# A change to a kernel

A Trainium2 kernel in raw Bass. Each change is traced through the code before it is run; then its result is given, and at the end why.

## The inputs

The reference program's inputs, by name, type and shape:

~~~text
x: float32 [32, 128, 128]
cond_64: float32 [32, 64]
mask_BxS_bf1: bool [32, 128]
L0_cond_wt: float32 [8, 128]
L0_cond_wg: float32 [8, 64]
L0_cond_w_gate: float32 [8, 128, 64]
L0_cond_w_up: float32 [8, 128, 64]
L0_cond_w_down: float32 [8, 64, 128]
L0_cond_sw_gate: float32 [128, 128]
L0_cond_sw_up: float32 [128, 128]
L0_cond_sw_down: float32 [128, 128]
L0_attn_W_qkv: float32 [128, 384]
L0_attn_b_qkv: float32 [384]
L0_attn_ln_w: float32 [128]
L0_attn_ln_b: float32 [128]
L0_cond2_g_norm: float32 [128]
L0_cond2_Wq: float32 [128, 1024]
L0_cond2_Wkv: float32 [128, 128]
L0_cond2_q_scale: float32 [64]
L0_cond2_k_scale: float32 [64]
L0_cond2_null_attn_bias: float32 [16]
L0_cond2_w0: float32 [1, 128]
L0_cond2_b0: float32 [128]
L0_cond2_g0: float32 [128]
L0_cond2_w1: float32 [128, 128]
L0_cond2_b1: float32 [128]
L0_cond2_g1: float32 [128]
L0_cond2_w2: float32 [128, 16]
L0_cond2_b2: float32 [16]
L0_cond2_Wout: float32 [1024, 128]
L0_cond2_g_out: float32 [128]
L0_ffn_w1_w: float32 [512, 128]
L0_ffn_w1_s: float32 [512]
L0_ffn_w2_w: float32 [512, 128]
L0_ffn_w2_s: float32 [512]
L0_ffn_h1_w: float32 [512, 512]
L0_ffn_h1_s: float32 [512]
L0_ffn_h2_w: float32 [512, 512]
L0_ffn_h2_s: float32 [512]
L0_ffn_w3_w: float32 [128, 512]
L0_ffn_w3_s: float32 [128]
~~~

## The kernel

This version passes the check below. Parts that the changes do not touch are left out, as marked.

~~~python
import concourse.bass as bass
from concourse import mybir
from contextlib import ExitStack
B, S, D = 32, 128, 128
GB = 4
NG = B // GB
GT = GB * S
E, EM = 8, 64
NC_ = E * EM // 128
NX = NC_ + 1
HEADS, DH = 16, 64
NP = HEADS // 2
NK = S + 1
HID = 512
NO = HID // 128
SPAN = 32
LN_EPS = 1e-5
BIG = 1e30
SCALE = 8.0
ORDER = {
    "pe": """
        rw.0 sim.0 exp.0 sim.1 exp.1-2 sim.2 exp.3 sim.3 exp.4 down.0 PT.0 sim.4 zT.0 PT.1 sim.5 qkv.0 l1.0 PT.2
# ... lines 23 to 29 stand in the diff
        PT.4 ex.6 PT.5 ex.7 l2.2 PV.1 PT.6 l2.3 ex.8 PT.7 ex.9 PV.2 ex.10 l3.0 PV.3 PT.8 l3.1 ex.11 PT.9 l3.2-3
        xnT.0 PT.10 ex.12 q.0 PV.4 q.1 ex.13 PT.11 q.2 ex.14 q.3 PT.12 ex.15 q.4-7 PV.5 PT.13-15 kT.0 PV.6-7
    """,
    "dve": """
        rw.0 xl.0 ln3.0 rwl.0 sim.0 exp.0 sim.1 exp.1-2 max.0 sim.2 exp.3 max.1-2 inv.0 sim.3 exp.4 zT.0 inv.1
# ... lines 35 to 41 stand in the diff
        pn.8-9 bias.14 ln2.0 pn.10-11 bias.15 pn.12-14 bias+.0 kv.0 pn.15 bias+.1-3 qn.0-3
    """,
    "sp": """
        rw.0 l4.0 maskn.0
    """,
}
def parsed(text):
    items = []
    for item in text.split():
        step, ks = item.split(".")
        first, *last = ks.split("-")
# ... lines 53 to 59 stand in the diff
SHIFT = {"A": 1, "B": 0, "C": -1}
USES = {"rw": "M", "exp": "MMM", "down": "M", "qkv": "MMM", "scores": "M", "mix": "M", "xnT": "M",
        "kv": "M", "q": "M", "ssq": "", "kT": "M", "sim": "SS", "PT": "T", "PV": "T", "zT": "M",
        "l1": "MM", "l2": "M", "l3": "M", "l4": "M"}
BANKS = {"M": 3, "S": 2, "T": 2}
def uses(step, k):
    if step == "qs":
        return "S" if k == 0 else ""
    return "MM" if (step, k) == ("exp", NX - 1) else USES.get(step, "")
def stages_of(it):
    return [s for s in "ABC" if 0 <= it + SHIFT[s] < NG]
def bank_plan():
    last, plan = {}, {}
    for it in range(-1, NG + 1):
        active, turn, here = stages_of(it), {r: 0 for r in BANKS}, {}
        for step, k in ORDER["pe"]:
            for n, ring in enumerate(uses(step, k)):
                bank = (ring, turn[ring] % BANKS[ring])
                turn[ring] += 1
                if STAGE[step] not in active:
                    continue
                here[step, k, n] = (bank, last.get(bank), it)
                last[bank] = (step, k, n, it)
        plan[it] = {u: (bank, before and (*before[:3], it - before[3])) for u, (bank, before, _) in here.items()}
    return plan
PLAN = bank_plan()
def layer_kernel(nc, a, out):
# ... lines 87 to 89 left out
    with ctx:
        def sb(name, shape, dt=fp32):
            return ctx.enter_context(nc.sbuf_tensor("sb_" + name, shape, dt))
        def sem(name):
            return ctx.enter_context(nc.semaphore("s_" + name))
        class Signal:
            def __init__(self, name, per_group):
                self.sem, self.per = sem(name), per_group
            def at(self, g, n):
                return max(g * self.per + n, 0)
        xg, xh, xl = sb("xg", [128, GT]), sb("xh", [128, GT], f32r), sb("xl", [128, GT], f32r)
        xs = sb("xs", [128, GB, D])
        x1 = sb("x1", [128, 3, GB, D])
        wgu = [sb("wgu" + n, [128, 2, NX * 128], f32r) for n in "hl"]
        wd = sb("wd", [128, NX, D])
        wqkv, wq2, wkv2, w12 = ([sb(name + n, [128, size], f32r) for n in "hl"]
                                for name, size in (("wqkv", 3 * D), ("wq2", HEADS * DH), ("wkv2", 2 * DH), ("w12", 2 * HID)))
        wout = sb("wout", [128, NP, D])
        h1, h2, w3 = sb("h1", [128, NO, HID]), sb("h2", [128, NO, HID]), sb("w3", [128, NO, D])
        wt, wgT, condT = sb("wt", [128, E]), sb("wgT", [64, E]), sb("condT", [64, B])
        pw1, pw2, pb2 = sb("pw1", [128, 128]), sb("pw2", [128, HEADS]), sb("pb2", [HEADS, 1])
        NCOL = 4 * NO + 8
        cols = sb("cols", [128, NCOL])
        w1s, w2s, h1s, h2s = (cols[:, NO * i:NO * i + NO] for i in range(4))
        bq, bk, gnorm, gout, qsc, ksc, nkey, nval = (cols[:, 4 * NO + i:4 * NO + i + 1] for i in range(8))
        NROW = 9 * 128 + 2 * DH + HEADS
        rows = sb("rows", [128, NROW])
        lnw, lnb, bv, w3s, pw0, pb0, pg0, pb1, pg1 = (rows[:, 128 * i:128 * i + 128] for i in range(9))
        nkey_r, nval_r = rows[:, 1152:1152 + DH], rows[:, 1152 + DH:1152 + 2 * DH]
        nbias = rows[:, 1152 + 2 * DH:NROW]
# ... lines 120 to 126 stand in the diff
        mhalf = sb("mhalf", [128, 16])
        route = sb("route", [128, B * E])[:]
        rg = sb("rg", [128, GB * E])
        wTh, wTl = sb("wTh", [E, GT], f32r), sb("wTl", [E, GT], f32r)
        bias0 = sb("bias0", [128, HEADS, S])
        biasm = sb("biasm", [128, HEADS, NK])
        maskn = sb("maskn", [128, GB, S])
        gs = sb("gs", [128, 2, GT])
        hT = sb("hT", [128, NX, GT])
        yT, xnT = ([sb(name + n, [128, GT], f32r) for n in "hl"] for name in ("yT", "xnT"))
        qT, kT = hT[:, 0], hT[:, 1]
        v1, st = (gs[:, n].rearrange("p (b d) -> p b d", b=GB) for n in range(2))
        sq = hT[:, 0:2]
        ksq = hT[:, 2, 0:GB * DH].rearrange("p (b d) -> p b d", b=GB)
        kd = hT[:, 2].rearrange("p (b n d) -> p b n d", b=GB, n=2)
        kv, n1 = (hT[:, n].rearrange("p (b d) -> p b d", b=GB) for n in (3, 4))
        bs = sb("bs", [128, 3, GB, 6])
        mv = sb("mv", [128, 3, GB, 2])
        ve = sb("ve", [128, 3, GB])
        idle = sb("idle", [128, 1])
        rstd = sb("rstd", [128, 3, GB])
        qs = sb("qs", [128, NP, GT])
        vs = sb("vs", [128, GB, DH])
        ss, rk = sb("ss", [128, GB]), sb("rk", [128, GB])
        qss, rq = sb("qss", [128, GB * HEADS]), sb("rq", [128, GB * HEADS])
        kbd = sb("kbd", [128, GB, 2, NK])
        sm = sb("sm", [128, HEADS, NK])
        nmx, den, rden = sb("nmx", [128, HEADS]), sb("den", [128, HEADS]), sb("rden", [128, HEADS])
        pT, oT = sb("pT", [128, HEADS, S]), sb("oT", [128, NP, S])
# ... lines 156 to 158 left out
        xT = qs[:].rearrange("p c t -> p (c t)")
# ... lines 160 to 163 left out
        prev = hB[0:HEADS, 2, 0:2 * S]
        cg = hB[0:64, 3, 0:B * E]
        r1 = [hB[:, 1, 64 + B * i:64 + B * (i + 1)] for i in range(6)]
        turned_bias = sm[:, :, 0:S]
# ... lines 168 to 182 left out
        toeplitz = nc.dram_tensor("toeplitz", (HEADS, 2 * S), fp32, kind="Internal").ap()
# ... lines 184 to 187 left out
        pa, pd, pp, pg = sem("pro_act"), sem("pro_dve"), sem("pro_pe"), sem("pro_pool")
        x_loaded, xs_loaded = Signal("x_loaded", 16), Signal("xs_loaded", 16)
        xb_ready = Signal("xb_ready", 1)
        x1_in_b, x1_in_c = Signal("x1_in_b", 1), Signal("x1_in_c", 1)
        own_x = Signal("own_x", 4)
        rw_taken, rw_psum, rw_turned = Signal("rw_taken", 1), Signal("rw_psum", 1), Signal("rw_turned", 1)
        expert_psum = Signal("expert_psum", 3 * NX - 1)
        x_high, x_low, w_high, w_low = Signal("x_high", 1), Signal("x_low", 1), sem("w_high"), sem("w_low")
        rw_low = Signal("rw_low", 1)
        gate_copied = Signal("gate_copied", NX)
        leaked = Signal("leaked", NX)
        upped = Signal("upped", NC_)
        hidden = Signal("hidden", NX)
        parts_high, parts_low = {n: sem("high_" + n) for n in parts}, {n: sem("low_" + n) for n in parts}
        y_low, xn_low, z_low = Signal("y_low", 1), Signal("xn_low", 1), Signal("z_low", 1)
        y_psum, y_copied = Signal("y_psum", 1), Signal("y_copied", 1)
        qkv_psum, qk_copied, v_ready = Signal("qkv_psum", 3), Signal("qk_copied", 2), Signal("v_ready", 1)
        scores_psum, banded = Signal("scores_psum", 1), Signal("banded", 1)
        mix_psum = Signal("mix_psum", 1)
        mixed = Signal("mixed", 1)
        n2_ready, xn_psum, xn_copied = Signal("n2_ready", 1), Signal("xn_psum", 1), Signal("xn_copied", 1)
        ln_var = {s: Signal("var_" + s, n) for s, n in (("x", 2), ("z", 1))}
        ln_eps = {s: Signal("eps_" + s, n) for s, n in (("x", 2), ("z", 1))}
        ln_rstd = {s: Signal("rstd_" + s, n) for s, n in (("x", 2), ("z", 1))}
        kv_psum, kv_copied, v_shifted = Signal("kv_psum", 1), Signal("kv_copied", 1), Signal("v_shifted", 1)
# ... lines 213 to 219 stand in the diff
        pt_psum = Signal("pt_psum", GB * 4)
        pt_copied = Signal("pt_copied", GB * 4)
        rden_ready, p_normed = Signal("rden_ready", GB * 4), Signal("p_normed", GB * 4)
        pv_psum, ot_copied = Signal("pv_psum", GB * 2), Signal("ot_copied", GB * 2)
        z_psum, n3_ready = Signal("z_psum", GB * 2), Signal("n3_ready", 1)
        zT_psum, zT_copied = Signal("zT_psum", 1), Signal("zT_copied", 1)
        l1_psum, silued, l1_ready = Signal("l1_psum", 2 * NO), Signal("silued", NO), Signal("l1_ready", NO)
        l2_psum, l2_ready = Signal("l2_psum", NO), Signal("l2_ready", NO)
        l3_psum, l3_ready = Signal("l3_psum", NO), Signal("l3_ready", NO)
        l4_psum, scaled, out_ready = Signal("l4_psum", 1), Signal("scaled", 1), Signal("out_ready", 1)
        stored = sem("stored")
        DRAINED = {}
        for c in range(NX):
            DRAINED |= {("exp", c, 0): (gate_copied, c + 1), ("exp", c, 2): (hidden, c + 1),
                        ("exp", c, 1): (upped, c + 1) if c < NC_ else (hidden, c + 1)}
        DRAINED |= {("rw", 0, 0): (rw_low, 1), ("down", 0, 0): (y_low, 1),
                    ("qkv", 0, 0): (qk_copied, 1), ("qkv", 0, 1): (qk_copied, 2), ("qkv", 0, 2): (v_ready, 1), ("scores", 0, 0): (banded, 1), ("mix", 0, 0): (mixed, 1),
                    ("xnT", 0, 0): (xn_low, 1), ("kv", 0, 0): (kv_copied, 1), ("qs", 0, 0): (ssq_copied, 1),
                    ("kT", 0, 0): (kT_copied, 1), ("zT", 0, 0): (z_low, 1), ("l4", 0, 0): (scaled, 1)}
        DRAINED |= {("q", c, 0): (q_copied, c + 1) for c in range(NP)}
        DRAINED |= {("sim", p // 2, p % 2): (biased, p + 1) for p in range(GB * NP)}
        DRAINED |= {("PT", n, 0): (pt_copied, n + 1) for n in range(4 * GB)}
        DRAINED |= {("PV", n, 0): (ot_copied, n + 1) for n in range(2 * GB)}
        for o in range(NO):
            DRAINED |= {("l1", o, 0): (silued, o + 1), ("l1", o, 1): (l1_ready, o + 1),
                        ("l2", o, 0): (l2_ready, o + 1), ("l3", o, 0): (l3_ready, o + 1)}
        def bank(it, step, k, n=0):
            return banks[PLAN[it][step, k, n][0]]
        def drained_before(it, step, k, n=0):
# ... lines 249 to 252 left out
            return signal, (SHIFT[STAGE[before[0]]] - before[3]) * signal.per + count
        def iterations(order, steps):
            def body(it):
                for step, k in order:
                    if STAGE[step] in stages_of(it):
                        steps[step](it, it + SHIFT[STAGE[step]], k)
# ... lines 259 to 262 left out
        def _(sp):
# ... lines 264 to 281 left out
            sp.dma_start(turned_bias, bass.AP(tensor=toeplitz.tensor, offset=0,
                                        ap=[[1, 128], [2 * S, HEADS], [1, S]])).then_inc(s_toepl, 16)
# ... lines 284 to 304 left out
            iterations(ORDER["sp"], {"rw": load_x, "maskn": load_mask, "l4": store})
            sp.wait_ge(stored, 16 * NG)
        @block.gpsimd
        def _(pool):
            pool.memset(ident[:], 0.0)
# ... lines 310 to 317 left out
            pool.iota(pi[:], [[0, 1]], base=S - 1, channel_multiplier=-1).then_inc(const, 1)
            pool.wait_ge(const, 1)
            pool.affine_select(ident[:], ident[:], [[-1, 128]], ALU.not_equal, 1.0, base=0, channel_multiplier=1)
            pool.affine_select(flip, flip, [[1, 128]], ALU.not_equal, 1.0, base=1 - S, channel_multiplier=1)
# ... lines 322 to 325 left out
            for e in range(E):
                pool.memset(prank[:, e:e + 1], float(E - e))
# ... lines 328 to 331 left out
            def power(out_, var, base, add, gate):
                pool.wait_ge(pd, gate)
                pool.tensor_scalar(prs[:, 0:1], var, add, 1.0, ALU.add, ALU.mult).then_inc(pg, 1)
# ... lines 335 to 360 left out
            def q_norm(it, g, k):
                pool.wait_ge(ssq_copied.sem, ssq_copied.at(g, 1))
                cut = slice(k * HEADS, (k + 1) * HEADS)
                pool.tensor_tensor(rq[:, cut], qss[:, cut], mhalf[:], ALU.pow).then_inc(q_rnorm.sem, 1)
            def bias(it, g, j):
# ... lines 366 to 368 left out
                pool.tensor_tensor(biasm[:, heads, 1:NK], bias0[:, heads],
                                   maskn[:, j // 4].unsqueeze(1).broadcast_to([128, 4, S]), ALU.add)\
                    .then_inc(bias_ready.sem, 1)
            def p_norm(it, g, j):
                heads = slice(j % 4 * 4, j % 4 * 4 + 4)
                pool.wait_ge(rden_ready.sem, rden_ready.at(g, j + 1))
                pool.tensor_tensor(sm[:, heads, 1:NK], sm[:, heads, 1:NK],
                                   rden[:, heads].unsqueeze(2).broadcast_to([128, 4, S]), ALU.mult)\
                    .then_inc(p_normed.sem, 1)
            iterations(ORDER["pool"], {"xb": add_lnb, "ln1": ln1, "ln2": ln2, "kv": k_norm, "qn": q_norm,
# ... lines 379 to 381 left out
        def _(act):
            for n in range(2):
# ... lines 384 to 386 left out
                act.activation(ph[2], banks["S", 0][:, 0:128], ACT.Copy).then_inc(pa, 1)
            act.wait_ge(pp, 4)
            act.wait_ge(load["pb2"], 16)
            act.activation(prev[:, 0:S], banks["S", 1][0:HEADS, 0:S], ACT.Identity, bias=pb2[:]).then_inc(pa, 1)
# ... lines 391 to 403 left out
            def expert(it, g, c):
# ... lines 405 to 409 left out
                act.activation(gs[:, c % 2], bank(it, "exp", c, 0)[:], ACT.Copy).then_inc(gate_copied.sem, 1)
# ... lines 411 to 414 left out
            def rw_copy(it, g, k):
                act.wait_ge(rw_psum.sem, rw_psum.at(g, 1))
                act.wait_ge(expert_psum.sem, expert_psum.at(g, 0))
                act.activation(wTh[:], bank(it, "rw", 0)[0:E], ACT.Copy).then_inc(rw_turned.sem, 1)
            def y_copy(it, g, k):
                act.wait_ge(y_psum.sem, y_psum.at(g, 1))
                act.wait_ge(qkv_psum.sem, qkv_psum.at(g, 0))
                act.activation(yT[0][:], bank(it, "down", 0)[:], ACT.Copy).then_inc(y_copied.sem, 1)
            def qk(it, g, k):
                for n, (dst, b) in enumerate(((qT, bq), (kT, bk))):
                    act.wait_ge(qkv_psum.sem, qkv_psum.at(g, n + 1))
                    act.wait_ge(scores_psum.sem, scores_psum.at(g, 0))
                    act.activation(dst, bank(it, "qkv", 0, n)[:], ACT.Identity, bias=b).then_inc(qk_copied.sem, 1)
            def xn(it, g, k):
# ... lines 429 to 431 left out
                act.activation(xnT[0][:], bank(it, "xnT", 0)[:], ACT.Copy, scale=gnorm).then_inc(xn_copied.sem, 1)
            def q_tile(it, g, c):
                act.wait_ge(q_psum.sem, q_psum.at(g, c + 1))
                act.wait_ge(ssq_psum.sem, ssq_psum.at(g, max(c - 1, 0)))
                act.activation(sq[:, c % 2], bank(it, "q", c)[:], ACT.Square).then_inc(q_squared.sem, 1)
            def kT_copy(it, g, k):
                act.wait_ge(kT_psum.sem, kT_psum.at(g, 1))
                act.wait_ge(sim_psum.sem, sim_psum.at(g, 0))
                src = bank(it, "kT", 0)[:].rearrange("p (b s) -> p b s", b=GB)
# ... lines 441 to 443 left out
            def exp(it, g, j):
# ... lines 445 to 448 left out
            def pt_copy(it, g, j):
# ... lines 450 to 452 left out
                act.activation(pT[:, heads].rearrange("p h s -> p (h s)"), bank(it, "PT", j)[:], ACT.Copy)\
                    .then_inc(pt_copied.sem, 1)
            def ot_copy(it, g, n):
# ... lines 456 to 458 left out
                act.activation(oT[:, pairs].rearrange("p c s -> p (c s)"), bank(it, "PV", n)[:],
                               ACT.Identity, bias=nval).then_inc(ot_copied.sem, 1)
            def zT_copy(it, g, k):
                act.wait_ge(zT_psum.sem, zT_psum.at(g, 1))
                act.wait_ge(l1_psum.sem, l1_psum.at(g, 0))
                act.activation(zT[0][:], bank(it, "zT", 0)[:], ACT.Copy, scale=gout).then_inc(zT_copied.sem, 1)
            def silu(it, g, o):
                act.wait_ge(l1_psum.sem, l1_psum.at(g, 2 * o + 1))
                act.wait_ge(l1_ready.sem, l1_ready.at(g, max(o - 1, 0)))
                act.activation(al[:, o % 2], bank(it, "l1", o, 0)[:], ACT.Silu, scale=w1s[:, o:o + 1])\
                    .then_inc(silued.sem, 1)
            def gelu2(it, g, o):
                act.wait_ge(l2_psum.sem, l2_psum.at(g, o + 1))
                act.wait_ge(l3_psum.sem, l3_psum.at(g, 0))
                act.activation(hB[:, o], bank(it, "l2", o)[:], ACT.Gelu, scale=h1s[:, o:o + 1]).then_inc(l2_ready.sem, 1)
            def gelu3(it, g, o):
                act.wait_ge(l3_psum.sem, l3_psum.at(g, o + 1))
                act.wait_ge(l2_psum.sem, l2_psum.at(g, NO))
                act.activation(hA[:, o], bank(it, "l3", o)[:], ACT.Gelu, scale=h2s[:, o:o + 1]).then_inc(l3_ready.sem, 1)
            act.wait_ge(load["cols"], 16)
            iterations(ORDER["act"], {"xh": x_split, "rw": rw_copy, "exp": expert, "down": y_copy, "qkv": qk,
                                           "xnT": xn, "q": q_tile, "kT": kT_copy,
                             "ex": exp, "PT": pt_copy, "PV": ot_copy, "zT": zT_copy,
                             "l1": silu, "l2": gelu2, "l3": gelu3})
        @block.vector
        def _(dve):
            done = [0]
            def link(ins):
                done[0] += 1
                ins.then_inc(pd, 1)
                dve.wait_ge(pd, done[0])
            def te(t):
# ... lines 491 to 499 stand in the diff
            link(dve.scalar_tensor_tensor(ph[3], pw0, pos[:], pb0, ALU.mult, ALU.add))
            link(dve.bn_stats(pst[:], ph[3]))
            link(dve.bn_aggr(pmv[:], pst[:]))
            dve.wait_ge(load["condT"], 16)
            dve.wait_ge(load["wgT"], 16)
            link(dve.tensor_tensor(cg.rearrange("p (b e) -> p b e", e=E), condT[:].unsqueeze(2).broadcast_to([64, B, E]),
                                   wgT[:].unsqueeze(1).broadcast_to([64, B, E]), ALU.mult))
            dve.wait_ge(pg, 2)
            link(dve.tensor_scalar(ph[0], ph[3], pmv[:, 0:1], prs[:, 1:2], ALU.subtract, ALU.mult))
            link(dve.tensor_tensor(ph[0], ph[0], pg0, ALU.mult))
            dve.wait_ge(pp, 2)
            link(dve.tensor_tensor(ph[3], banks["S", 1][:, 0:128], pb1, ALU.add))
            link(dve.bn_stats(pst[:], ph[3]))
            link(dve.bn_aggr(pmv[:], pst[:]))
            dve.wait_ge(pg, 4)
            link(dve.tensor_scalar(ph[0], ph[3], pmv[:, 0:1], prs[:, 1:2], ALU.subtract, ALU.mult))
            link(dve.tensor_tensor(ph[0], ph[0], pg1, ALU.mult))
            link(dve.tensor_tensor(nks, nkey_r, nkey_r, ALU.mult))
            link(dve.tensor_reduce(nkr[:, 0:1], nks, AX, ALU.add))
            dve.wait_ge(load["cols"], 16)
            link(dve.tensor_scalar(nkr[:, 1:2], nkr[:, 0:1], 1e-24, None, ALU.max))
            link(dve.tensor_copy(nkr[:, 0:1], nkey))
            dve.wait_ge(pg, 5)
            for b in range(GB):
                for n in range(2):
                    half = slice(64 * n, 64 * n + 64)
                    ins = dve.tensor_scalar(kbd[half, b, n, 0:1], nkr[half, 0:1], nkr[half, 2:3], ksc[half],
                                            ALU.mult, ALU.mult)
# ... lines 528 to 532 left out
            link(dve.tensor_scalar(lgt, banks["M", 0][:, 0:B * E], 0.5, None, ALU.mult))
# ... lines 534 to 538 left out
            link(dve.tensor_tensor(te(rt[2]), te(rt[1]), over(r1[2]), ALU.mult))
            rank = prank[:].unsqueeze(1).broadcast_to([128, B, E])
            def pick(scores, top, onehot):
                link(dve.tensor_reduce(top, te(scores), AX, ALU.max))
                link(dve.tensor_tensor(te(rt[3]), te(scores), over(top), ALU.is_equal))
                link(dve.tensor_tensor(te(rt[3]), te(rt[3]), rank, ALU.mult))
# ... lines 545 to 547 left out
            link(dve.scalar_tensor_tensor(rt[5], rt[4], -4.0, rt[2], ALU.mult, ALU.add))
# ... lines 549 to 553 left out
            link(dve.tensor_tensor(route, route, rt[2], ALU.mult))
            link(dve.tensor_tensor(te(route), te(route), over(r1[1]), ALU.mult))
# ... lines 556 to 563 left out
            def low(dst, src, high, scale, signal):
                if scale is None:
                    dve.tensor_tensor(dst, src, high.bitcast(fp32), ALU.subtract).then_inc(signal.sem, 1)
                else:
                    dve.scalar_tensor_tensor(dst, src, scale, high.bitcast(fp32), ALU.mult, ALU.subtract)\
                        .then_inc(signal.sem, 1)
            def y_split(it, g, k):
                dve.wait_ge(y_copied.sem, y_copied.at(g, 1))
                dve.wait_ge(qkv_psum.sem, qkv_psum.at(g, 0))
                low(yT[1][:], bank(it, "down", 0)[:], yT[0][:], None, y_low)
            def xn_split(it, g, k):
# ... lines 575 to 577 left out
                low(xnT[1][:], bank(it, "xnT", 0)[:], xnT[0][:], gnorm, xn_low)
            def z_split(it, g, k):
                dve.wait_ge(zT_copied.sem, zT_copied.at(g, 1))
                dve.wait_ge(l1_psum.sem, l1_psum.at(g, 0))
                low(zT[1][:], bank(it, "zT", 0)[:], zT[0][:], gout, z_low)
            def expert(it, g, c):
# ... lines 584 to 586 left out
                dve.scalar_tensor_tensor(gs[:, c % 2], gs[:, c % 2], 0.01, gs[:, c % 2], ALU.mult, ALU.max)\
# ... lines 588 to 591 left out
                dve.wait_ge(ssq_psum.sem, ssq_psum.at(g, 0))
                dve.wait_ge(kT_psum.sem, kT_psum.at(g, 0))
                dve.wait_ge(xn_psum.sem, xn_psum.at(g, 0))
                if c < NC_:
                    dve.tensor_tensor(gs[:, c % 2], bank(it, "exp", c, 1)[:], gs[:, c % 2], ALU.mult)\
# ... lines 597 to 599 left out
                    dve.tensor_tensor(hT[:, c], bank(it, "exp", c, 2)[:], gs[:, c % 2], ALU.mult)\
                        .then_inc(hidden.sem, 1)
                else:
                    dve.tensor_tensor(hT[:, c], bank(it, "exp", c, 1)[:], gs[:, c % 2], ALU.mult)\
# ... lines 604 to 611 left out
            def rw_split(it, g, k):
                dve.wait_ge(rw_turned.sem, rw_turned.at(g, 1))
                dve.wait_ge(expert_psum.sem, expert_psum.at(g, 0))
                dve.tensor_tensor(wTl[:], bank(it, "rw", 0)[0:E], wTh[:].bitcast(fp32), ALU.subtract)\
                    .then_inc(rw_low.sem, 1)
            def values(it, g, k):
                dve.wait_ge(qkv_psum.sem, qkv_psum.at(g, 3))
                dve.wait_ge(mix_psum.sem, mix_psum.at(g, 0))
                dve.tensor_tensor(v1, bank(it, "qkv", 0, 2)[:].rearrange("p (b d) -> p b d", b=GB), row4(bv), ALU.add)\
                    .then_inc(v_ready.sem, 1)
            def banding(it, g, k):
                dve.wait_ge(scores_psum.sem, scores_psum.at(g, 1))
                dve.wait_ge(mix_psum.sem, mix_psum.at(g, 0))
                dve.tensor_tensor(st, bank(it, "scores", 0)[:].rearrange("p (b s) -> p b s", b=GB),
                                  band[:].unsqueeze(1).broadcast_to([128, GB, S]), ALU.mult).then_inc(banded.sem, 1)
# ... lines 627 to 635 left out
            def norm(dst, src, which, signal):
                for b in range(GB):
                    ins = dve.tensor_scalar(dst[:, b], src[:, b], mv[:, which, b, 0:1], rstd[:, which, b:b + 1],
                                            ALU.subtract, ALU.mult)
                ins.then_inc(signal.sem, 1)
            def mix_stats(it, g, k):
                dve.wait_ge(mix_psum.sem, mix_psum.at(g, 1))
                stats(bank(it, "mix", 0)[:].rearrange("p (b d) -> p b d", b=GB), 0, own_x, g, 0, ln_var["x"])
            def ln_1(it, g, k):
# ... lines 645 to 647 left out
                norm(n1, bank(it, "mix", 0)[:].rearrange("p (b d) -> p b d", b=GB), 0, mixed)
                dve.wait_ge(mixed.sem, mixed.at(g, 1))
                dve.tensor_tensor(n1, n1, row4(lnw), ALU.mult).then_inc(own_x.sem, 1)
# ... lines 651 to 660 left out
            def move_to_c(it, g, k):
# ... lines 662 to 668 left out
            def keys(it, g, k):
                dve.wait_ge(kv_psum.sem, kv_psum.at(g, 1))
                dve.tensor_copy(kv.rearrange("p b d -> p (b d)"), bank(it, "kv", 0)[:]).then_inc(kv_copied.sem, 1)
                dve.wait_ge(kv_copied.sem, kv_copied.at(g, 1))
                dve.tensor_tensor(ksq, kv[:, :, 0:DH], kv[:, :, 0:DH], ALU.mult).then_inc(own_k.sem, 1)
                dve.wait_ge(own_k.sem, own_k.at(g, 1))
                dve.tensor_reduce(ss[:], ksq, AX, ALU.add).then_inc(own_k.sem, 1)
                dve.wait_ge(own_k.sem, own_k.at(g, 2))
                dve.tensor_scalar(ss[:], ss[:], 1e-24, None, ALU.max).then_inc(k_squares.sem, 1)
            def values_shift(it, g, k):
                dve.wait_ge(kv_copied.sem, kv_copied.at(g, 1))
                dve.wait_ge(pv_psum.sem, pv_psum.at(g, 0))
                dve.tensor_tensor(vs[:], kv[:, :, DH:2 * DH], nval_r.unsqueeze(1).broadcast_to([128, GB, DH]), ALU.subtract)\
                    .then_inc(v_shifted.sem, 1)
            def q_copy(it, g, c):
                dve.wait_ge(q_squared.sem, q_squared.at(g, c + 1))
                dve.wait_ge(sim_psum.sem, sim_psum.at(g, 0))
                dve.tensor_scalar(qs[:, c], bank(it, "q", c)[:], qsc, None, ALU.mult).then_inc(q_copied.sem, 1)
            def mask_scores(it, g, k):
                dve.wait_ge(mask_loaded.sem, mask_loaded.at(g, 16))
                dve.wait_ge(bias_ready.sem, bias_ready.at(g, 0))
                dve.tensor_scalar(maskn[:], mask[:], -1.0, BIG, ALU.add, ALU.mult).then_inc(mask_row.sem, 1)
            def keys_normed(it, g, k):
                dve.wait_ge(k_rnorm.sem, k_rnorm.at(g, 1))
                dve.wait_ge(kT_psum.sem, kT_psum.at(g, 0))
                for n in range(2):
                    ins = dve.tensor_tensor(kd[:, :, n], kv[:, :, 0:DH], rk[:].unsqueeze(2).broadcast_to([128, GB, DH]),
                                            ALU.mult)
# ... lines 697 to 705 stand in the diff
                dve.wait_ge(bias_ready.sem, bias_ready.at(g, j + 1))
                dve.wait_ge(pt_psum.sem, pt_psum.at(g, j - 3))
                for m in range(2):
                    dve.wait_ge(sim_psum.sem, sim_psum.at(g, 2 * j + m + 1))
                    for n in range(2):
                        h = 4 * (j % 4) + 2 * m + n
                        ins = dve.scalar_tensor_tensor(sm[:, h], bank(it, "sim", j, m)[:, n * NK:(n + 1) * NK],
                                                       rq[:, k * HEADS + h:k * HEADS + h + 1], biasm[:, h],
                                                       ALU.mult, ALU.add)
                    ins.then_inc(biased.sem, 1)
            def maxima(it, g, j):
                heads = slice(j % 4 * 4, j % 4 * 4 + 4)
                dve.wait_ge(biased.sem, biased.at(g, 2 * j + 2))
                dve.tensor_reduce(nmx[:, heads], sm[:, heads], AX, ALU.max, negate=True).then_inc(max_ready.sem, 1)
            def sums_inverse(it, g, j):
                heads = slice(j % 4 * 4, j % 4 * 4 + 4)
                dve.wait_ge(exps.sem, exps.at(g, j + 1))
                dve.reciprocal(rden[:, heads], den[:, heads]).then_inc(rden_ready.sem, 1)
            z_rows = zbank[:].rearrange("p (b d) -> p b d", b=GB)
            def z_stats(it, g, k):
                dve.wait_ge(z_psum.sem, z_psum.at(g, 2 * GB))
                stats(z_rows, 2, own_z, g, 0, ln_var["z"])
            def ln_z(it, g, k):
                dve.wait_ge(ln_rstd["z"].sem, ln_rstd["z"].at(g, 1))
                dve.wait_ge(ln_var["z"].sem, ln_var["z"].at(g, 1))
                dve.wait_ge(zT_psum.sem, zT_psum.at(g, 0))
                norm(n3, z_rows, 2, n3_ready)
            def gated(it, g, o):
                dve.wait_ge(silued.sem, silued.at(g, o + 1))
                dve.wait_ge(l1_psum.sem, l1_psum.at(g, 2 * o + 2))
                dve.wait_ge(l4_psum.sem, l4_psum.at(g, 0))
                dve.scalar_tensor_tensor(hA[:, o], bank(it, "l1", o, 1)[:], w2s[:, o:o + 1], al[:, o % 2],
                                         ALU.mult, ALU.mult).then_inc(l1_ready.sem, 1)
            def result(it, g, k):
                dve.wait_ge(l4_psum.sem, l4_psum.at(g, 1))
                dve.wait_ge(stored, g * 16)
                dve.tensor_tensor(res[:], bank(it, "l4", 0)[:].rearrange("p (b d) -> p b d", b=GB), row4(w3s), ALU.mult)\
                    .then_inc(scaled.sem, 1)
                dve.wait_ge(scaled.sem, scaled.at(g, 1))
                dve.wait_ge(x1_in_c.sem, x1_in_c.at(g, 1))
# ... lines 746 to 752 stand in the diff
        @block.tensor
        def _(pe):
            pe.wait_ge(const, 3)
            pe.wait_ge(load["pw1"], 16)
            pe.wait_ge(load["pw2"], 16)
            for n in range(2):
                pe.wait_ge(pa, 1 + 2 * n)
                pe.transpose(banks["S", 0][:, 0:128], ph[1], ident[:]).then_inc(pp, 1)
                pe.wait_ge(pa, 2 + 2 * n)
                if n == 0:
                    pe.matmul(banks["S", 1][:, 0:128], ph[2], pw1[:], start=True, stop=True).then_inc(pp, 1)
                else:
                    pe.matmul(banks["S", 1][0:HEADS, 0:S], pw2[:], ph[2], start=True, stop=True).then_inc(pp, 1)
            pe.wait_ge(pd, 4)
            pe.wait_ge(load["wt"], 16)
            pe.wait_ge(load["xT"], 16)
            pe.matmul(banks["M", 0][:, 0:B * E], ones[:], cg, start=True, stop=True)
            for b in range(B):
                ins = pe.matmul(banks["M", 0][:, b * E:(b + 1) * E], xT[:, b * S:(b + 1) * S], wt[:],
                                start=False, stop=True, skip_group_check=True)
            ins.then_inc(pp, 1)
            pe.wait_ge(s_toepl, 16)
            for n in range(4):
                pe.matmul(banks["ST"[n // 2], n % 2][:], flip, turned_bias[:, 4 * n:4 * n + 4],
                          start=True, stop=True).then_inc(pp, 1)
            pe.wait_ge(pa, 10)
            def three(ps, w, x, start=True, stop=True):
                for n, (i, j) in enumerate(((0, 0), (0, 1), (1, 0))):
                    ins = pe.matmul(ps, w[i], x[j], start=start and n == 0, stop=stop and n == 2)
                return ins
            def free(it, step, k, n=0, *data):
                events = {signal: SHIFT[STAGE[step]] * signal.per + count for signal, count in data}
# ... lines 785 to 790 left out
                return bank(it, step, k, n)
# ... lines 792 to 798 left out
            def expert(it, g, c):
                cut = slice(c * 128, (c + 1) * 128)
                for n in range(2):
                    three(free(it, "exp", c, n, (x_low, 1))[:], [w[:, n, cut] for w in wgu], (xh[:], xl[:]))\
                        .then_inc(expert_psum.sem, 1)
                if c < NC_:
                    ps = free(it, "exp", c, 2, (rw_low, 1))
                    pe.matmul(ps[:], sel[:, c], wTh[:], start=True, stop=False)
                    pe.matmul(ps[:], sel[:, c], wTl[:], start=False, stop=True).then_inc(expert_psum.sem, 1)
            def rw_turn(it, g, k):
                ps = free(it, "rw", 0, 0, (rw_taken, 1))
                for b in range(GB):
                    ins = pe.transpose(ps[0:E, b * S:(b + 1) * S], rg[:, b * E:(b + 1) * E], ident[:])
                ins.then_inc(rw_psum.sem, 1)
            def down(it, g, k):
                weights("wd")
                ps = free(it, "down", 0, 0, (hidden, 1))
                for c in range(NX):
                    if c > 0:
                        pe.wait_ge(hidden.sem, hidden.at(g, c + 1))
                    ins = pe.matmul(ps[:], wd[:, c], hT[:, c], start=(c == 0), stop=(c == NX - 1))
                ins.then_inc(y_psum.sem, 1)
            def qkv(it, g, k):
                weights("wqkv")
                for n in range(2):
                    three(free(it, "qkv", 0, n, (y_low, 1))[:], [w[:, n * D:(n + 1) * D] for w in wqkv],
                          [y[:] for y in yT]).then_inc(qkv_psum.sem, 1)
                ps = free(it, "qkv", 0, 2)
                for b in range(GB):
                    ins = three(ps[:, b * D:(b + 1) * D], [y[:, b * S:(b + 1) * S] for y in yT],
                                [w[:, 2 * D:3 * D] for w in wqkv])
                ins.then_inc(qkv_psum.sem, 1)
            def scores(it, g, k):
                ps = free(it, "scores", 0, 0, (qk_copied, 2))
                for b in range(GB):
                    cut = slice(b * S, (b + 1) * S)
                    ins = pe.matmul(ps[:, cut], kT[:, cut], qT[:, cut], start=True, stop=True)
                ins.then_inc(scores_psum.sem, 1)
            def mix(it, g, k):
                ps = free(it, "mix", 0, 0, (v_ready, 1), (banded, 1))
                for b in range(GB):
                    ins = pe.matmul(ps[:, b * D:(b + 1) * D], st[:, b], v1[:, b], start=True, stop=True)
                ins.then_inc(mix_psum.sem, 1)
            def turn(it, step, src, ready, g, signal):
                ps = free(it, step, 0, 0, (ready, 1))
                for b in range(GB):
                    ins = pe.transpose(ps[:, b * S:(b + 1) * S], src(b), ident[:])
                ins.then_inc(signal.sem, 1)
            def xn_turn(it, g, k):
                turn(it, "xnT", lambda b: n1[:, b], n2_ready, g, xn_psum)
            def kv_proj(it, g, k):
                weights("wkv2")
                ps = free(it, "kv", 0, 0, (xn_low, 1))
                for b in range(GB):
                    ins = three(ps[:, b * 128:(b + 1) * 128], [x[:, b * S:(b + 1) * S] for x in xnT], [w[:] for w in wkv2])
                ins.then_inc(kv_psum.sem, 1)
            def q_proj(it, g, c):
                weights("wq2")
                three(free(it, "q", c, 0, (xn_low, 1))[:], [w[:, c * 128:(c + 1) * 128] for w in wq2], [x[:] for x in xnT])\
                    .then_inc(q_psum.sem, 1)
            def q_sum(it, g, c):
# ... lines 860 to 868 stand in the diff
                k = j // 4
                for m in range(2):
                    pe.matmul(free(it, "sim", j, m, (kT_copied, 1), (q_copied, NP))[:, 0:2 * NK],
                              qs[:, 2 * (j % 4) + m, k * S:(k + 1) * S], kbd[:, k].rearrange("p n s -> p (n s)"), start=True, stop=True).then_inc(sim_psum.sem, 1)
            def p_turn(it, g, j):
                ps = free(it, "PT", j, 0, (p_normed, j + 1))
                for h in range(4):
                    ins = pe.transpose(ps[:, h * S:(h + 1) * S], sm[:, j % 4 * 4 + h, 1:NK], ident[:])
                ins.then_inc(pt_psum.sem, 1)
            def pv(it, g, n):
                ps = free(it, "PV", n, 0, (v_shifted, 1), (pt_copied, 2 * n + 2))
                for odd in range(2):
                    ins = pe.matmul(ps[DH * odd:DH * (odd + 1)].rearrange("p (h s) -> p h s", h=4), vs[:, n // 2],
                                    pT[:, n % 2 * 8 + odd:n % 2 * 8 + 8:2], start=True, stop=True)
                ins.then_inc(pv_psum.sem, 1)
            def z_proj(it, g, n):
                weights("wout")
                if n == 0:
                    pe.wait_ge(n3_ready.sem, n3_ready.at(g, 0))
                pe.wait_ge(ot_copied.sem, ot_copied.at(g, n + 1))
                k = n // 2
                for c in range(n % 2 * 4, n % 2 * 4 + 4):
                    ins = pe.matmul(zbank[:, k * D:(k + 1) * D], oT[:, c], wout[:, c], start=(c == 0), stop=(c == NP - 1))
                ins.then_inc(z_psum.sem, 1)
            def z_turn(it, g, k):
                turn(it, "zT", lambda b: n3[:, b], n3_ready, g, zT_psum)
            def layer1(it, g, o):
                weights("w12")
                for n in range(2):
                    first = n * HID + o * 128
                    three(free(it, "l1", o, n, (z_low, 1))[:], [w[:, first:first + 128] for w in w12], [z[:] for z in zT])\
                        .then_inc(l1_psum.sem, 1)
            def layer(step, w, src, ready, signal):
                def part(it, g, o):
                    weights("h1", "h2")
                    ps = free(it, step, o, 0, (ready, 1 if o == 0 else NO))
                    for c in range(NO):
                        if o == 0 and c > 0:
                            pe.wait_ge(ready.sem, ready.at(g, c + 1))
                        ins = pe.matmul(ps[:], w[:, c, o * 128:(o + 1) * 128], src[:, c], start=(c == 0), stop=(c == NO - 1))
                    ins.then_inc(signal.sem, 1)
                return part
            def layer4(it, g, k):
                weights("w3")
                ps = free(it, "l4", 0, 0, (l3_ready, NO))
                for b in range(GB):
                    for c in range(NO):
                        ins = pe.matmul(ps[:, b * D:(b + 1) * D], hA[:, c, b * S:(b + 1) * S], w3[:, c],
                                        start=(c == 0), stop=(c == NO - 1))
# ... lines 918 to 924 stand in the diff
    import numpy as np
    import concourse.bacc as bacc
    from concourse.bass_utils import run_bass_kernel_spmd
    x, cond = np.asarray(inputs["x"]), np.asarray(inputs["cond_64"])
    i = {k: np.asarray(v) for k, v in inputs.items()}
    L = {k[3:]: v for k, v in i.items() if k.startswith("L0_")}
    def tiles(w):
        return w.reshape(-1, 128, w.shape[1]).transpose(1, 0, 2)
    def col(v):
        return v.reshape(-1, 128).T
    twice = lambda v: np.concatenate([v, v])
    wexp = lambda w, s: np.concatenate([w.transpose(1, 0, 2).reshape(D, E * EM), s], axis=1)
    arrays = {
        "x": x,
        "xT": x.reshape(B * S, D).T,
        "mask": i["mask_BxS_bf1"].reshape(B * S),
        "cols": np.concatenate(
            [col(L["ffn_w1_s"]), col(L["ffn_w2_s"]), col(L["ffn_h1_s"]), col(L["ffn_h2_s"]),
             col(L["attn_b_qkv"][0:D]), col(L["attn_b_qkv"][D:2 * D]), col(L["cond2_g_norm"]), col(L["cond2_g_out"]),
             col(twice(L["cond2_q_scale"])), col(twice(L["cond2_k_scale"])), col(twice(cond[0])), col(twice(cond[1]))],
            axis=1),
        "rows": np.concatenate(
            [L["attn_ln_w"], L["attn_ln_b"], L["attn_b_qkv"][2 * D:], L["ffn_w3_s"], L["cond2_w0"][0], L["cond2_b0"],
             L["cond2_g0"], L["cond2_b1"], L["cond2_g1"], cond[0], cond[1], L["cond2_null_attn_bias"]])[None],
        "wt": L["cond_wt"].T, "wgT": L["cond_wg"].T, "condT": cond.T,
# ... lines 950 to 961 left out
    out = nc.dram_tensor("out_y", (B, S, D), mybir.dt.float32, kind="ExternalOutput").ap()
# ... lines 963 to 965 left out
~~~

## The check

Each version is built for the chip and then run in the instruction-level simulator with its race detector on. The run must end, and the outputs must be finite and agree with the reference within bounds. A version can fail by a data race, a semaphore race, a deadlock, NaN or inf, wrong values, a read of memory that it has not written, or a refusal by the build. The simulator fills memory that was never written with NaN and refuses most reads of bytes that still belong to an earlier tile.

## Change 1, to the kernel above

~~~diff
--- before.py
+++ after.py
@@ -23,7 +23,7 @@
         sim.6 l1.1 PV.0 l1.2-3 l2.0 sim.7 PT.3 scores.0 l2.1 PT.4 sim.8 z.0 PT.5 l2.2 sim.9 l2.3 mix.0 PV.1 PT.6
         sim.10 l3.0 PT.7 sim.11 z.1 PV.2 sim.12 PV.3 PT.8 l3.1 z.2 PT.9 sim.13 l3.2-3 z.3 xnT.0 PT.10 sim.14
         PV.4 q.0-1 sim.15 PT.11 kv.0 qs.0 l4.0 qs.1 q.2-3 PT.12 q.4 qs.2 PV.5 qs.3 q.5 z.4 qs.4 q.6 qs.5 q.7
-        qs.6 PT.13 qs.7 PT.14 z.5 PT.15 kT.0 PV.6-7 z.6-7
+        qs.6 PT.13 qs.7 PT.14 z.5 qst.0 PT.15 kT.0 PV.6-7 z.6-7
     """,
     "act": """
         xh.0 rw.0 exp.0-4 ex.0-2 PT.0 down.0 zT.0 ex.3 PT.1 qkv.0 l1.0-1 PT.2 l1.2-3 ex.4-5 PT.3 PV.0 l2.0-1
@@ -35,7 +35,7 @@
         max.3 inv.2 sim.4 down.0 zl.0 inv.3 sim.5 move1.0 max.4 qkv.0 l1.0 max.5 l1.1-2 sim.6 l1.3 inv.4 move2.0
         max.6 sim.7 inv.5 scores.0 max.7 sim.8 max.8 inv.6 sim.9 inv.7 mix.0 max.9 sim.10 sim.11 inv.8 max.10
         inv.9 ln1.0 inv.10 sim.12 max.11 ln2.0 sim.13 max.12 xnT.0 inv.11 sim.14 max.13 q.0 sim.15 inv.12 max.14
-        q.1 kv.0 inv.13 max.15 l4.0 inv.14 maskn.0 q.2-3 inv.15 kT.0 q.4-7 ssq.0 vs.0
+        q.1 kv.0 inv.13 max.15 l4.0 inv.14 maskn.0 q.2-3 inv.15 kT.0 q.4-7 ssq.0 ssc.0 vs.0
     """,
     "pool": """
         zT.0 pn.0 bias.4 pn.1 bias.5 pn.2 bias.6 pn.3 bias.7-10 pn.4 bias.11 pn.5-7 bias.12 ln1.0 bias.13 xb.0
@@ -53,7 +53,7 @@
         items += [(step, k) for k in range(int(first), int(last[0] if last else first) + 1)]
     return items
 ORDER = {engine: parsed(text) for engine, text in ORDER.items()}
-STAGE = {s: "A" for s in ("rw", "exp", "down", "qkv", "scores", "mix", "xnT", "kv", "q", "qs", "ssq", "qn", "kT",
+STAGE = {s: "A" for s in ("rw", "exp", "down", "qkv", "scores", "mix", "xnT", "kv", "q", "qs", "qst", "ssq", "ssc", "qn", "kT",
                           "bias+", "maskn", "xb", "ln1", "ln2", "xh", "xl", "rwl", "vs")}
 STAGE |= {s: "B" for s in ("bias", "sim", "max", "ex", "inv", "pn", "PT", "PV", "z", "move2")}
 STAGE |= {s: "C" for s in ("ln3", "zT", "zl", "l1", "l2", "l3", "l4", "move1")}
@@ -120,7 +120,8 @@
         mask = sb("mask", [128, GB, S], u8)
         ident = sb("ident", [128, 128])
         band = sb("band", [128, 128])
-        halves = sb("halves", [128, 2])
+        heads2 = sb("heads2", [128, 64])
+        ssT = sb("ssT", [128, S])
         ones = sb("ones", [64, 128])
         sel = sb("sel", [E, NC_, 128], f32r)
         eps = sb("eps", [128, GB])
@@ -213,7 +214,8 @@
         k_squares, k_rnorm, k_normed = Signal("k_squares", 1), Signal("k_rnorm", 1), Signal("k_normed", 1)
         kT_psum, kT_copied = Signal("kT_psum", 1), Signal("kT_copied", 1)
         q_psum, q_squared, q_copied = Signal("q_psum", NP), Signal("q_squared", NP), Signal("q_copied", NP)
-        ssq_psum, ssq_copied, q_rnorm = Signal("ssq_psum", NP), Signal("ssq_copied", 1), Signal("q_rnorm", GB)
+        ssq_psum, ssq_scaled, q_rnorm = Signal("ssq_psum", NP), Signal("ssq_scaled", 1), Signal("q_rnorm", GB)
+        ssq_turned, ssq_copied = Signal("ssq_turned", 1), Signal("ssq_copied", 1)
         mask_row, bias_ready = Signal("mask_row", 1), Signal("bias_ready", 4 * GB)
         sim_psum, biased = Signal("sim_psum", GB * NP), Signal("biased", GB * NP)
         max_ready, exps = Signal("max_ready", GB * 4), Signal("exps", GB * 4)
@@ -491,9 +493,11 @@
                 return t.rearrange("p (b e) -> p b e", e=E)
             def over(t):
                 return t.unsqueeze(2).broadcast_to([128, B, E])
+            dve.memset(heads2[:, 0:30], 0.0)
+            dve.memset(heads2[:, 32:64], 0.0)
             for n in range(2):
                 for m in range(2):
-                    dve.memset(halves[64 * m:64 * m + 64, n:n + 1], float(n == m))
+                    dve.memset(heads2[64 * m:64 * m + 64, 30 + n:31 + n], float(n == m))
             dve.wait_ge(load["rows"], 16)
             dve.wait_ge(const, 3)
             dve.tensor_copy(sel[:].rearrange("e c m -> e (c m)"), sel_raw).then_inc(w_low, 1)
@@ -697,9 +701,15 @@
                 ins.then_inc(k_normed.sem, 1)
             def q_sums(it, g, k):
                 dve.wait_ge(ssq_psum.sem, ssq_psum.at(g, NP))
+                dve.wait_ge(ssq_turned.sem, ssq_turned.at(g, 0))
+                dve.tensor_scalar(ssT[:], bank(it, "qs", 0)[:, 0:S], 1.0 / SCALE ** 2, 1e-24 / SCALE ** 2,
+                                  ALU.mult, ALU.max).then_inc(ssq_scaled.sem, 1)
+            def q_sums_copy(it, g, k):
+                dve.wait_ge(ssq_turned.sem, ssq_turned.at(g, 1))
                 dve.wait_ge(biased.sem, biased.at(g, 0))
-                dve.tensor_scalar(qss[:], bank(it, "qs", 0)[:, 0:GB * HEADS], 1.0 / SCALE ** 2, 1e-24 / SCALE ** 2,
-                                  ALU.mult, ALU.max).then_inc(ssq_copied.sem, 1)
+                dve.tensor_copy(qss[:].rearrange("p (b h) -> p b h", b=GB),
+                                bank(it, "qs", 0)[:, S:2 * S].rearrange("p (b h) -> p b h", b=GB)[:, :, 0:HEADS])\
+                    .then_inc(ssq_copied.sem, 1)
             def score(it, g, j):
                 k = j // 4
                 dve.wait_ge(q_rnorm.sem, q_rnorm.at(g, k + 1))
@@ -746,7 +756,7 @@
                 dve.tensor_tensor(res[:], res[:], x1[:, 2], ALU.add).then_inc(out_ready.sem, 1)
             iterations(ORDER["dve"], {
                 "rw": rw_take, "exp": expert, "qkv": values, "scores": banding, "mix": mix_stats, "ln1": ln_1, "ln2": ln_2,
-                "kv": keys, "kT": keys_normed, "q": q_copy, "ssq": q_sums, "maskn": mask_scores, "move1": move_to_c,
+                "kv": keys, "kT": keys_normed, "q": q_copy, "ssq": q_sums, "ssc": q_sums_copy, "maskn": mask_scores, "move1": move_to_c,
                 "move2": move_to_b, "sim": score, "max": maxima, "inv": sums_inverse,
                 "xl": x_split, "vs": values_shift, "down": y_split, "xnT": xn_split, "zl": z_split, "rwl": rw_split,
                 "ln3": z_stats, "zT": ln_z, "l1": gated, "l4": result})
@@ -860,9 +870,13 @@
                 ps = free(it, "qs", 0) if c == 0 else bank(it, "qs", 0)
                 pe.wait_ge(q_squared.sem, q_squared.at(g, c + 1))
                 for b in range(GB):
-                    ins = pe.matmul(ps[:, b * HEADS + 2 * c:b * HEADS + 2 * c + 2], sq[:, c % 2, b * S:(b + 1) * S],
-                                    halves[:], start=True, stop=True)
+                    ins = pe.matmul(ps[32 * b:32 * b + 32, 0:S], heads2[:, 30 - 2 * c:62 - 2 * c],
+                                    sq[:, c % 2, b * S:(b + 1) * S], start=(c == 0), stop=(c == NP - 1),
+                                    skip_group_check=True)
                 ins.then_inc(ssq_psum.sem, 1)
+            def q_sums_turn(it, g, k):
+                pe.wait_ge(ssq_scaled.sem, ssq_scaled.at(g, 1))
+                pe.transpose(bank(it, "qs", 0)[:, S:2 * S], ssT[:], ident[:]).then_inc(ssq_turned.sem, 1)
             def k_turn(it, g, k):
                 turn(it, "kT", lambda b: kd[:, b].rearrange("p n d -> p (n d)"), k_normed, g, kT_psum)
             def sim(it, g, j):
@@ -918,7 +932,7 @@
                 ins.then_inc(l4_psum.sem, 1)
             iterations(ORDER["pe"], {
                 "rw": rw_turn, "exp": expert, "down": down, "qkv": qkv, "scores": scores, "mix": mix, "xnT": xn_turn,
-                "kv": kv_proj, "q": q_proj, "qs": q_sum, "kT": k_turn, "sim": sim, "PT": p_turn, "PV": pv,
+                "kv": kv_proj, "q": q_proj, "qs": q_sum, "qst": q_sums_turn, "kT": k_turn, "sim": sim, "PT": p_turn, "PV": pv,
                 "z": z_proj, "zT": z_turn, "l1": layer1, "l2": layer("l2", h1, hA, l1_ready, l2_psum),
                 "l3": layer("l3", h2, hB, l2_ready, l3_psum), "l4": layer4})
 def kernel(**inputs):
~~~

### Trace

1. The hunks, in the diff's order.
 - PE order: `qst.0` inserted between `z.5` and `PT.15`.
 - DVE order: `ssc.0` inserted between `ssq.0` and `vs.0`.
 - `STAGE`: `qst` and `ssc` join stage A.
 - SBUF: `halves` [128,2] goes; `heads2` [128,64] and `ssT` [128,128] come.
 - Semaphores: `ssq_scaled` and `ssq_turned` are new; `ssq_copied` stays with one count per group.
 - DVE prologue: memsets fill `heads2`.
 - DVE steps: `q_sums` now writes `ssT`; `q_sums_copy` writes `qss`; the `biased` wait moves to the second.
 - DVE and PE step maps gain `ssc` and `qst`.
 - PE: `q_sum` accumulates over c into partitions 32b to 32b+31, columns 0 to 127; `q_sums_turn` transposes into columns 128 to 255.

2. Are the `heads2` bytes complete and right? The memsets cover columns 0–29 and 32–63 with zero, and columns 30 and 31 on partitions 0–63 and 64–127 with `float(n == m)`. These are disjoint and total 64 columns. The slice is `heads2[:, 30 - 2 * c:62 - 2 * c]`: c=0 gives 30:62, c=3 gives 24:56, c=7 gives 16:48. Each is 32 wide and in bounds. Column 30+n lands at local column 2c+n: 0,1 for c=0; 6,7 for c=3; 14,15 for c=7. Partition half m=n selects the head in that half of `sq`, so head 2c+n gets its own sum.

3. Does PE see those memsets? They precede the first `link(...)` on DVE, which increments `pd`, and PE has `pe.wait_ge(pd, 4)` before all its group work. The Trainium skill's VectorE page says the next op does not start until the pipe empties, with an exception for instructions not held, and warns that this is no visibility fence without a semaphore. Here the consumer is across a semaphore several linked DVE operations later, including DVE's own waits on `pd`. Ordered.

4. Does accumulation in one bank survive four open groups? At c=0, b=0..3 issue with `start=(c == 0)`, all into one bank at partitions 0, 32, 64 and 96. A first matmul clears the whole 2 KiB bank's bits, which could wipe the neighbour groups. The Trainium skill's PSUM page restricts the clearing on trn2 to the 32-partition quadrants written, and says that groups in different quadrants are independent. Each output is exactly 32 rows, one quadrant, so b=1's start leaves b=0's bits set. For c=1..6 each matmul adds 32 rows, of which all but two are zero; c=7 closes the group. Rows 16–31 of each quadrant receive zeros, hence all 128 partitions are written.

5. Could another start land in that bank between `qs.0` and `qs.7`? The bank is from ring S, which the bank plan gives only to `sim` and `qs`. In the PE order `sim.15` precedes `qs.0`, and no `sim` follows until the next iteration. The steps in between (`l4`, `q`, `PT`, `PV`, `z`) take rings M, T or `zbank`. Nothing intrudes.

6. Operand legality. `heads2` slice is [128,32] stationary, `sq[:, c % 2, b * S:(b + 1) * S]` is [128,128] moving, and output is [32,128]. Contraction starts at partition 0 on both. The TensorE page of the Trainium skill permits output column tiles at 0/32/64/96, so b=3 at 96 is inside the rule. `skip_group_check=True` is given for the interleaved groups. `qst` takes `ssT` [128,128] fp32 and writes fp32 PSUM.

7. Indexing after the turn. `ssT[32b+h, s]` becomes column S+32b+h of row s. `bank[:, S:2 * S]` viewed as `(b h)` with b=4 has h=32; `[:, :, 0:HEADS]` picks 16. Destination `qss` as b=4, h=16 is column 16b+h. `q_norm` cuts `k * HEADS:(k + 1) * HEADS`, and `score` uses `rq[:, k * HEADS + h]`. Same layout as before. The scale and max are applied once, in `q_sums`; the zero rows become a small positive floor and are dropped by the slice.

8. Bank traffic between PE and DVE. `q_sums` waits `ssq_psum` at 8(g+1), so all 32 matmuls of the group are done. `qst` waits `ssq_scaled` at g+1, so DVE's read is over before PE writes. `ssc` waits `ssq_turned` at g+1. The next `sim` in this bank is gated through `DRAINED["qs", 0, 0] = (ssq_copied, 1)`, which is now raised by the last reader. The lookup body of `drained_before` is partly left out, but its key and count are unchanged. `uses("qst", 0)` is empty, so the bank plan does not move.

9. Buffer reuse. `ssT` for group g is written after `ssq_turned.at(g, 0)` = g, i.e. after the earlier transpose; for g=0 the wait is on 0. `qss` is rewritten after `biased.at(g, 0)` = 32g, which needs every `score` of earlier groups, each of which waited on `q_rnorm`, so the Pool reads are finished. `sq` is still guarded by `ssq_psum.at(g, max(c - 1, 0))`: ACT writes slot c%2 after the sums of c−2.

10. Does the new handshake deadlock? PE at `qst.0` needs DVE to reach `ssq.0`. DVE ahead of it has `q.2-3 inv.15 kT.0 q.4-7`. `kT.0` needs Pool's `kv.0`, which stands after `pn.14` and `bias+.0`, fed by `inv.14` and `maskn.0`, both earlier on DVE. `q.7` needs ACT's square, which needs PE's `q.7` and sums through `qs.5`; both precede `qst`. PE's `PT.13`, `PT.14` and `z.5` before `qst` need `pn.14`, ACT's `PT.12` copy, which comes before `q.4-7` on ACT, and ACT's `PV.5` copy, which comes after `q.7`; neither copy needs `ssc`.

 In the other direction, DVE's `ssc.0` needs only `qst`. What it holds back is `vs.0`, used by PE's PV of the next iteration, and Pool's `qn`, last in its order. PE's remaining `PT.15` needs `pn.15`, fed by `inv.15`, already past on DVE. No cycle. With it=−1 stage B is absent and the chain is shorter; at it=NG neither new step runs.

11. Space and names. Growth is 256+512−8 = 760 bytes per partition, small. Two semaphores are added. Both new steps are in `STAGE` and in their engine's map; no printed use of `halves` remains.

12. Weighing: no fault was found. The riskiest new access is the four-quadrant interleaved accumulation, closed by the one-quadrant output `ps[32 * b:32 * b + 32, 0:S]` and each group's own `start=(c == 0)`. The partition-96 output is the remaining builder risk. The forecast is a pass.

Verdict before the run: it passes the check (chance of passing: 85 in 100).

### Result

The version passed the check. It also gave the right result on a Trainium2 chip.

## Why change 1 passed

A near version failed with a data race:

~~~text
RaceCondition: Single-core race (core 0)
WRITE(sb_heads2) without proper synchronization with prior op WRITE(sb_heads2) which is DVE instruction #1, but this WRITE is only synchronized with DVE instructions through #0.
Prior Instruction I-3121 : DVE Memset out=[dt.float32@sb_heads2_set:[[64, 128], [1, 64]]] mode=Const constant=0 
Current Instruction I-3122 : DVE Memset out=[dt.float32@sb_heads2_set+30:[[64, 64], [1, 1]]] mode=Const constant=1065353216 
~~~

From that version to this one:

~~~diff
--- before.py
+++ after.py
@@ -494,7 +494,9 @@
             def over(t):
                 return t.unsqueeze(2).broadcast_to([128, B, E])
-            dve.memset(heads2[:], 0.0)
+            dve.memset(heads2[:, 0:30], 0.0)
+            dve.memset(heads2[:, 32:64], 0.0)
             for n in range(2):
-                dve.memset(heads2[64 * n:64 * n + 64, 30 + n:31 + n], 1.0)
+                for m in range(2):
+                    dve.memset(heads2[64 * m:64 * m + 64, 30 + n:31 + n], float(n == m))
             dve.wait_ge(load["rows"], 16)
             dve.wait_ge(const, 3)
~~~

The place most easily broken is the fill of `heads2` on DVE, by memsets with no wait between them. Here `dve.memset(heads2[:, 0:30], 0.0)` and `dve.memset(heads2[:, 32:64], 0.0)` leave columns 30 and 31 alone. The double loop then writes each of those columns once per partition half with `float(n == m)`. Thirty, thirty-two and two columns make 64, and no byte is written twice.

The near version cleared all of `heads2[:]` and then put 1.0 into `heads2[64 * n:64 * n + 64, 30 + n:31 + n]`. Its message names that pair: I-3121, 64 columns on 128 partitions with constant 0, and I-3122, one element at +30 on 64 partitions with constant 1065353216, the bits of 1.0. They overlap in column 30, partitions 0–63, and I-3122 was synchronized only through DVE instruction #0, while I-3121 is #1. The deciding rule comes from the message: queue order on DVE does not order two writes to the same bytes.

The four accumulation groups in one bank hold by the PSUM page's rule, since `ps[32 * b:32 * b + 32, 0:S]` is one quadrant per group.

The trace in hindsight. The forecast was right. Step 2 came nearest to the deciding point: it counted the `heads2` columns and called the memsets "disjoint", but used that only for coverage and did not say that overlapping unsynchronized writes would race; step 12 ranked the quadrant accumulation as riskiest instead. Step 3 asked only about the path from DVE to PE, not about the memsets among themselves. Step 4 gave the correct quadrant rule. Step 8 rested in part on the left-out body of `drained_before`. The passing run and the right result on the chip settle the two doubts left open, the builder's view of the output at partition 96 and that lookup, for this kernel.

To carry over. When a constant tile is built by several memsets on one engine with no wait between them, check that their regions are disjoint as well as complete; a full clear followed by a partial set is an unsynchronized double write that the race detector refuses.
